# Three chained masked multi-head attentions with feed-forward and final layer norm

A Trainium2 kernel in raw Bass, and a series of changes to it. Each change is traced through the code, then its result is given.

The kernel runs 24 units, three attention stages of eight batches each, through a software pipeline in which one step holds unit `a` in projection, `b` in row maxima, `c` and `c_before` in softmax and value weighting, and `d` in normalisation, output projection and, by stage, feed-forward or layer norm. SP loads and stores and passes the stacked high and low parts of queries and keys through HBM images. PE does the matmuls and transposes in eight PSUM banks, while DVE, ACT and Pool evacuate, mask, exponentiate and finish the arithmetic. `steps` groups iterations with equal work into loops, and `reached` and `landed` emit semaphore waits whose presence depends on the first iteration's `u_min`. Many handed-over buffers exist twice, by parity of the unit, and the `back` arguments order their reuse.

## The inputs

The reference program's inputs, by name, type and shape:

~~~text
x: float32 [8, 256, 256]
ctx_1024: float32 [8, 256, 256]
mask_Bx1xSxS2_bk0: bool [8, 1, 256, 256]
mask_Bx1xSxS2_bf1: bool [8, 1, 256, 256]
mask_BxSxS2_ik1: int32 [8, 256, 256]
L0_xattn_sWq: float32 [256, 256]
L0_xattn_sbq: float32 [256]
L0_xattn_sWk: float32 [256, 256]
L0_xattn_sbk: float32 [256]
L0_xattn_sWv: float32 [256, 256]
L0_xattn_sbv: float32 [256]
L0_xattn_sWo: float32 [256, 256]
L0_xattn_sbo: float32 [256]
L0_xattn_cWq: float32 [256, 256]
L0_xattn_cbq: float32 [256]
L0_xattn_cWk: float32 [256, 256]
L0_xattn_cbk: float32 [256]
L0_xattn_cWv: float32 [256, 256]
L0_xattn_cbv: float32 [256]
L0_xattn_cWo: float32 [256, 256]
L0_xattn_cbo: float32 [256]
L0_xattn_W1: float32 [256, 1024]
L0_xattn_b1: float32 [1024]
L0_xattn_W2: float32 [1024, 256]
L0_xattn_b2: float32 [256]
L1_xattn_W_Q: float32 [256, 256]
L1_xattn_W_K: float32 [256, 256]
L1_xattn_W_V: float32 [256, 256]
L1_xattn_W_O: float32 [256, 256]
L1_xattn_gamma: float32 [256]
L1_xattn_beta: float32 [256]
~~~

## The kernel

This version passes the check below.

~~~python
from contextlib import ExitStack
import numpy as np
import concourse.bass as bass
from concourse import mybir
P = 128
BATCH, TOKENS, WIDTH, HEADS, HIDDEN = 8, 256, 256, 16, 1024
HEAD = WIDTH // HEADS
STAGES = 3
UNITS = STAGES * BATCH
HALVES = WIDTH // P
PAIRS = HEADS // 2
PARTS = 3
HALF_ROWS = PARTS * HEAD
STACK_ROWS = 2 * HALF_ROWS
MAX_ROWS = STACK_ROWS + 4
GROUPS = 4
SHIFT = 6
SCALE = HEAD ** -0.5
BIG = 1.0e30
HUGE = 3.0e38
EPS = 1e-5
NEWTON = 3
NEWTON_OPS = 4 * NEWTON
F32 = mybir.dt.float32
F32R = mybir.dt.float32r
BF16 = mybir.dt.bfloat16
U8 = mybir.dt.uint8
I32 = mybir.dt.int32
ALU = mybir.AluOpType
ACT = mybir.ActivationFunctionType
class Unit:
    def __init__(self, n, n_min, p):
        self.n, self.p = n, p
        self.u = n * 2 + p
        self.u_min = 2 * n_min + p
        self.stage = self.u_min // BATCH
        self.valid = 0 <= self.u_min < UNITS
        self.batch = self.u - BATCH * self.stage
def reached(eng, sem, unit, per, count, back=0):
    least = per * (unit.u_min - back) + count
    if unit.u_min - back >= 0 and least > 0:
        eng.wait_ge(sem, unit.u * per + (count - per * back))
def landed(eng, sem, unit, per, back=0):
    if unit.u_min - 2 * back >= 0:
        eng.wait_ge(sem[unit.p], (unit.n - back + 1) * per)
def apart(eng, sem):
    eng.sem_inc(sem, 1)
def steps():
    def work(i):
        out = []
        for par in range(2):
            for ahead in (2, 1, 0, -1, -2):
                u = 2 * i + par + ahead
                has_stage = ahead in (2, -2) and 0 <= u < UNITS
                out.append((u // BATCH if has_stage else 0 <= u < UNITS, u >= 2))
        return out
    runs = []
    for i in range(-1, UNITS // 2 + 1):
        if runs and work(i) == work(runs[-1][0]):
            runs[-1][1] = i + 1
        else:
            runs.append([i, i + 1])
    return runs
def run_steps(eng, body):
    for first, end in steps():
        def two_steps(i):
            for par in range(2):
                def at(ahead):
                    o = par + ahead
                    return Unit(i + o // 2, first + o // 2, o % 2)
                body(at(2), at(1), at(0), at(-1), at(-2))
        if end - first == 1:
            two_steps(first)
        else:
            with eng.Fori(first, end) as i:
                two_steps(i)
def head_of(slot):
    return slot // 2 + (slot % 2) * PAIRS
def build(nc, t):
    ctx = ExitStack()
    with ctx:
        def sb(name, shape, dt=F32):
            return ctx.enter_context(nc.sbuf_tensor(name, shape, dt))
        def sem(name):
            return ctx.enter_context(nc.semaphore(name))
        def sem2(name):
            return [sem(f"{name}{p}") for p in range(2)]
        def two(name, shape, dt=F32):
            return [sb(f"{name}{p}", shape, dt) for p in range(2)]
        w = [{c: sb(f"w{c}{s}", [P, HALVES, WIDTH]) for c in "qkvo"} for s in range(STAGES)]
        w1 = sb("w1", [P, HALVES, HIDDEN])
        w2 = sb("w2", [P, HIDDEN // P, WIDTH])
        cols = sb("cols", [P, 2 * 3 * HALVES])
        zero_col = sb("zero_col", [P, HALVES])
        b1 = sb("b1", [P, HIDDEN // P])
        b2 = sb("b2", [P, HALVES])
        bv = sb("bv", [P, STAGES, WIDTH])
        gamma = sb("gamma", [P, WIDTH])
        beta = sb("beta", [P, WIDTH])
        ident = sb("ident", [P, P])
        ones = sb("ones", [P, P], BF16)
        max_sign = sb("max_sign", [P, HEADS])
        xq = two("xq", [P, HALVES, TOKENS])
        xkv = two("xkv", [P, HALVES, TOKENS])
        raw32 = two("raw32", [P, 2, HALVES, TOKENS], I32)
        raw_words = [r[:, :, :, 0:TOKENS // 4] for r in raw32]
        raw8 = [r[:].bitcast(U8)[:, :, :, 0:TOKENS] for r in raw32]
        allow = sb("allow", [P, 2, HALVES, TOKENS], BF16)
        some = sb("some", [P, TOKENS], BF16)
        none = sb("none", [P, TOKENS], BF16)
        some_big = sb("some_big", [P, HALVES])
        bias = two("bias", [P, HALVES, TOKENS], BF16)
        seen = sb("seen", [P, HALVES, TOKENS], BF16)
        ident16 = sb("ident16", [P, P], BF16)
        bias_a = two("bias_a", [P, HALVES, TOKENS], BF16)
        v_a = two("v_a", [P, HALVES, WIDTH])
        qf = sb("qf", [P, HALVES, TOKENS])
        kf = sb("kf", [P, HALVES, TOKENS])
        q_parts = sb("q_parts", [P, 2, HALVES, TOKENS], F32R)
        k_parts = sb("k_parts", [P, 2, HALVES, TOKENS], F32R)
        q_stack = two("q_stack", [P, PAIRS, TOKENS], F32R)
        k_stack = two("k_stack", [P, HEADS, TOKENS], F32R)
        mx = two("mx", [P, HALVES, HEADS])
        m_parts = sb("m_parts", [HEADS, 2, TOKENS], F32R)
        probs = sb("probs", [P, GROUPS, 4, HALVES * TOKENS])
        bias_c = two("bias_c", [P, HALVES * TOKENS], BF16)
        v_c = two("v_c", [P, HALVES, HEADS, 32])
        sums = two("sums", [P, GROUPS, TOKENS])
        rcp = sb("rcp", [P, HALVES, HEADS])
        ctx_tok = sb("ctx_tok", [P, HALVES, WIDTH])
        ctx_feat = sb("ctx_feat", [P, HALVES, TOKENS])
        res = two("res", [P, HALVES, TOKENS])
        hid = sb("hid", [P, HIDDEN // P, TOKENS])
        stats = sb("stats", [P, HALVES, 6])
        aggr = sb("aggr", [P, HALVES, 2])
        var_eps = sb("var_eps", [P, HALVES])
        guess_bits = sb("guess_bits", [P, HALVES], I32)
        rstd = sb("rstd", [P, 2, HALVES])
        newton = sb("newton", [P, 3, HALVES])
        def bank(name):
            return ctx.enter_context(nc.psum_tensor(name, [P, 512], F32))
        ps_a = bank("ps_a")
        ps_s = [bank(f"ps_s{i}") for i in range(2)]
        ps_t = [bank(f"ps_t{i}") for i in range(2)]
        ps_o = bank("ps_o")
        ps_d = [bank(f"ps_d{i}") for i in range(2)]
        x_wait = nc.dram_tensor("x_wait", [UNITS, WIDTH, TOKENS], F32).ap()
        q_img = nc.dram_tensor("q_img", [2, 2, PARTS, HEAD, PAIRS, TOKENS], F32).ap()
        k_img = nc.dram_tensor("k_img", [2, 2, PARTS, HEAD, PAIRS, TOKENS], F32).ap()
        m_img = nc.dram_tensor("m_img", [2, 2, 2, PAIRS, TOKENS], F32).ap()
        const_in, const_set, const_set2 = sem("const_in"), sem("const_set"), sem("const_set2")
        in_ready = sem2("in_ready")
        img_written = sem2("img_written")
        stack_ready = [sem2("stack_ready_lo"), sem2("stack_ready_hi")]
        m_written, m_ready = sem2("m_written"), sem2("m_ready")
        res_ready, stored = sem2("res_ready"), sem2("stored")
        count_mm, q_mm, k_mm, v_mm = sem("count_mm"), sem("q_mm"), sem("k_mm"), sem("v_mm")
        m_turned, s_mm, t_mm, pv_mm = sem("m_turned"), sem("s_mm"), sem("t_mm"), sem("pv_mm")
        sums_turned, ctx_turned, o_mm = sem("sums_turned"), sem("ctx_turned"), sem("o_mm")
        hid_mm, ffn_mm = sem("hid_mm"), sem("ffn_mm")
        allow_set, some_set, none_set, big_set = sem("allow_set"), sem("some_set"), sem("none_set"), sem("big_set")
        bias_a_set, bias_set, q_out, v_out = sem("bias_a_set"), sem("bias_set"), sem("q_out"), sem("v_out")
        max_set, m_lo, rcp_set, normed = sem("max_set"), sem("m_lo"), sem("rcp_set"), sem("normed")
        y_set, y_set2, z_set, handed_v = sem("y_set"), sem("y_set2"), sem("z_set"), sem("handed_v")
        d_done, ln_stats, ln_aggr, ln_gamma, ln_out = (
            sem("d_done"), sem("ln_stats"), sem("ln_aggr"), sem("ln_gamma"), sem("ln_out"))
        k_out, q_hi, k_hi, m_hi, exp_done = sem("k_out"), sem("q_hi"), sem("k_hi"), sem("m_hi"), sem("exp_done")
        sums_out, ctx_out, handed, relu_done = sem("sums_out"), sem("ctx_out"), sem("handed"), sem("relu_done")
        q_lo, k_lo, rstd_set = sem("q_lo"), sem("k_lo"), sem("rstd_set")
        dve_passed, pool_passed, sp_passed = sem("dve_passed"), sem("pool_passed"), sem("sp_passed")
        guess, seen_set = sem("guess"), sem("seen_set")
        CONSTS = 4 * STAGES + 2 + 1 + 2 + 2 + 2 + 1 + 1
        def col(stage, which):
            if stage == 2:
                return zero_col
            o = (3 * stage + "qko".index(which)) * HALVES
            return cols[:, o:o + HALVES]
        def feat(ap):
            return ap.rearrange("(t p) q -> p t q", p=P)
        block = ctx.enter_context(nc.Block())
        @block.sync
        def _(sp):
            for s in range(STAGES):
                for c in "qkvo":
                    sp.dma_start(w[s][c][:], feat(t[f"w{c}{s}"])).then_inc(const_in, 16)
            sp.dma_start(w1[:], feat(t["w1"])).then_inc(const_in, 16)
            sp.dma_start(w2[:], feat(t["w2"])).then_inc(const_in, 16)
            sp.dma_start(cols[:], t["cols"]).then_inc(const_in, 16)
            sp.dma_start(b1[:], t["b1"]).then_inc(const_in, 16)
            sp.dma_start(b2[:], t["b2"]).then_inc(const_in, 16)
            for s in range(2):
                sp.dma_start(bv[:, s, :], t[f"bv{s}"].broadcast_to([P, WIDTH])).then_inc(const_in, 16)
            sp.dma_start(gamma[:], t["gamma"].broadcast_to([P, WIDTH])).then_inc(const_in, 16)
            sp.dma_start(beta[:], t["beta"].broadcast_to([P, WIDTH])).then_inc(const_in, 16)
            sp.dma_start(ident[:], t["ident"]).then_inc(const_in, 16)
            sp.dma_start(max_sign[STACK_ROWS:P, :], t["max_sign"]).then_inc(const_in, 16)
            def load(a):
                reached(sp, v_mm, a, 1, 1, back=2)
                apart(sp, sp_passed)
                reached(sp, allow_set, a, 2, 2, back=2)
                apart(sp, sp_passed)
                x_in = t["x"][a.batch] if a.stage == 0 else x_wait[a.u]
                if a.stage > 0:
                    landed(sp, stored, a, 16, back=BATCH // 2)
                    apart(sp, sp_passed)
                sp.dma_start(xq[a.p][:], feat(x_in)).then_inc(in_ready[a.p], 16)
                kv_in = t["x"][a.batch] if a.stage == 0 else t["ctx"][a.batch]
                sp.dma_start(xkv[a.p][:], feat(kv_in)).then_inc(in_ready[a.p], 16)
                raw = raw32 if a.stage == 2 else raw_words
                for o in range(2):
                    sp.dma_start(raw[a.p][:, o], t[f"mask{a.stage}"][a.batch, o].rearrange("(t p) q -> p t q", p=P)
                                 ).then_inc(in_ready[a.p], 16)
            def write_stacks(a):
                landed(sp, stack_ready[0], a, 48, back=1)
                apart(sp, sp_passed)
                landed(sp, stack_ready[1], a, 48, back=1)
                apart(sp, sp_passed)
                for parts, img, order, done in ((q_parts, q_img, (0, 0, 1), q_lo), (k_parts, k_img, (0, 1, 0), k_lo)):
                    reached(sp, done, a, 1, 1)
                    apart(sp, sp_passed)
                    for c, part in enumerate(order):
                        dst = img[a.p, :, c].rearrange("t r j q -> j r t q")
                        for t_ in range(HALVES):
                            sp.dma_start(dst[:, :, t_, :], parts[:, part, t_, :].bitcast(F32)).then_inc(img_written[a.p], 16)
            def read_stacks(a, g):
                landed(sp, img_written, a, 16 * 12)
                apart(sp, sp_passed)
                reached(sp, t_mm, a, HEADS, 8 * g + 8, back=2)
                apart(sp, sp_passed)
                j = slice(4 * g, 4 * g + 4)
                sem_ = stack_ready[g][a.p]
                sp.dma_start(q_stack[a.p][0:STACK_ROWS, j, :].bitcast(F32),
                             q_img[a.p].rearrange("t c r j q -> (t c r) j q")[:, j, :]).then_inc(sem_, 16)
                for half in range(2):
                    sp.dma_start(k_stack[a.p][half * HALF_ROWS:(half + 1) * HALF_ROWS,
                                              half * PAIRS + 4 * g:half * PAIRS + 4 * g + 4, :].bitcast(F32),
                                 k_img[a.p, half].rearrange("c r j q -> (c r) j q")[:, j, :]).then_inc(sem_, 16)
            def pass_max(c):
                landed(sp, m_ready, c, 16, back=1)
                apart(sp, sp_passed)
                reached(sp, m_lo, c, 1, 1)
                apart(sp, sp_passed)
                for half in range(2):
                    sp.dma_start(m_img[c.p, half].rearrange("c j q -> j c q"),
                                 m_parts[half * PAIRS:(half + 1) * PAIRS].bitcast(F32)).then_inc(m_written[c.p], 16)
                landed(sp, m_written, c, 32)
                apart(sp, sp_passed)
                reached(sp, t_mm, c, HEADS, HEADS, back=2)
                apart(sp, sp_passed)
                sp.dma_start(q_stack[c.p][STACK_ROWS:MAX_ROWS].bitcast(F32),
                             m_img[c.p].rearrange("t c j q -> (t c) j q")).then_inc(m_ready[c.p], 16)
            def load_res(d):
                landed(sp, stored, d, 16, back=1)
                apart(sp, sp_passed)
                x_in = t["x"][d.batch] if d.stage == 0 else x_wait[d.u]
                sp.dma_start(res[d.p][:], feat(x_in)).then_inc(res_ready[d.p], 16)
            def store(d):
                if d.stage == 2:
                    eng_out = t["out"][d.batch].rearrange("(t p) e -> p t e", p=P)
                    sp.wait_ge(ln_out, d.batch + 1)
                    apart(sp, sp_passed)
                    sp.dma_start(eng_out, res[d.p][:]).then_inc(stored[d.p], 16)
                else:
                    reached(sp, d_done, d, 1, 1)
                    apart(sp, sp_passed)
                    sp.dma_start(feat(x_wait[d.u + BATCH]), res[d.p][:]
                                 ).then_inc(stored[d.p], 16)
            def step(a, b, c, c_before, d):
                if a.valid:
                    load(a)
                if d.valid:
                    load_res(d)
                if c.valid:
                    pass_max(c)
                if b.valid:
                    read_stacks(b, 1)
                if a.valid:
                    write_stacks(a)
                if d.valid:
                    store(d)
                if a.valid:
                    read_stacks(a, 0)
            run_steps(sp, step)
            for p in range(2):
                sp.wait_ge(stored[p], 16 * UNITS // 2)
        @block.tensor
        def _(pe):
            mm = nc.tensor.matmul
            def count_keys(a):
                reached(pe, allow_set, a, 2, 1)
                reached(pe, v_out, a, 1, 1, back=1)
                reached(pe, m_lo, a, 1, 1, back=2)
                for k in range(HALVES):
                    mm(ps_a[:, 0:TOKENS], ones[:], allow[:, 0, k, :], start=(k == 0), stop=(k == HALVES - 1))
                for q in range(HALVES):
                    for k in range(HALVES):
                        last = mm(ps_a[:, TOKENS + 2 * q:TOKENS + 2 * q + 2], allow[:, 0, k, q * P:(q + 1) * P],
                                  ones[:, 0:2], start=(k == 0), stop=(k == HALVES - 1))
                last.then_inc(count_mm, 1)
            def project(weights, moving, done):
                for m in range(HALVES):
                    for k in range(HALVES):
                        last = mm(ps_a[:, m * TOKENS:(m + 1) * TOKENS], weights[:, k, m * P:(m + 1) * P],
                                  moving[:, k, :], start=(k == 0), stop=(k == HALVES - 1))
                last.then_inc(done, 1)
            def project_q(a):
                landed(pe, in_ready, a, 64)
                reached(pe, some_set, a, 1, 1)
                reached(pe, big_set, a, 1, 1)
                project(w[a.stage]["q"], xq[a.p], q_mm)
            def project_k(a):
                reached(pe, q_out, a, 2, 2)
                project(w[a.stage]["k"], xkv[a.p], k_mm)
            def project_v(a):
                reached(pe, k_out, a, 2, 2)
                for m in range(HALVES):
                    for k in range(HALVES):
                        last = mm(ps_a[:, m * WIDTH:(m + 1) * WIDTH], xkv[a.p][:, k, m * P:(m + 1) * P],
                                  w[a.stage]["v"][:, k, :], start=(k == 0), stop=(k == HALVES - 1))
                last.then_inc(v_mm, 1)
            def scores(b, slot):
                if slot % 8 == 0:
                    landed(pe, stack_ready[slot // 8], b, 48)
                reached(pe, max_set, b, 2 * HEADS, 2 * slot - 2)
                if slot < 2:
                    reached(pe, max_set, b, 2 * HEADS, 2 * HEADS + 2 * slot - 2, back=1)
                for q in range(HALVES):
                    last = mm(ps_s[slot % 2][:, q * TOKENS:(q + 1) * TOKENS],
                              q_stack[b.p][0:STACK_ROWS, slot // 2, q * P:(q + 1) * P],
                              k_stack[b.p][0:STACK_ROWS, head_of(slot), :], start=True, stop=True)
                last.then_inc(s_mm, 1)
            def turn_max(c):
                reached(pe, max_set, c, 2 * HEADS, 2 * HEADS)
                reached(pe, v_out, c, 1, 1)
                if c.u_min + 1 < UNITS:
                    reached(pe, v_out, c, 1, 2)
                for q in range(HALVES):
                    last = nc.tensor.transpose(ps_a[0:HEADS, q * P:(q + 1) * P], mx[c.p][:, q, :], ident[:])
                last.then_inc(m_turned, 1)
            def scores_less_max(c, slot):
                if slot == 0:
                    landed(pe, m_ready, c, 16)
                    reached(pe, handed, c, 2, 2)
                reached(pe, exp_done, c, HEADS, slot - 1)
                if slot < 1:
                    reached(pe, exp_done, c, HEADS, HEADS + slot - 1, back=1)
                mm(ps_t[slot % 2][:], ident16[:], bias_c[c.p][:], start=True, stop=False, skip_group_check=True)
                for k in range(HALVES):
                    last = mm(ps_t[slot % 2][:, k * TOKENS:(k + 1) * TOKENS],
                              k_stack[c.p][0:MAX_ROWS, head_of(slot), k * P:(k + 1) * P],
                              q_stack[c.p][0:MAX_ROWS, slot // 2, :], start=False, stop=(k == HALVES - 1),
                              skip_group_check=True)
                last.then_inc(t_mm, 1)
            def weigh_values(c, g):
                reached(pe, exp_done, c, HEADS, 4 * g + 4)
                if g == 0:
                    reached(pe, handed, c, 2, 2)
                if g % 2 == 0:
                    reached(pe, sums_out, c, 2, g // 2)
                for k in range(HALVES):
                    for j in range(4):
                        last = mm(ps_o[32 * j:32 * j + 32, (g % 2) * TOKENS:(g % 2 + 1) * TOKENS],
                                  v_c[c.p][:, k, 4 * g + j, :], probs[:, g, j, k * TOKENS:(k + 1) * TOKENS],
                                  start=(k == 0), stop=(k == HALVES - 1), tile_position=(0, 32 * j))
                last.then_inc(pv_mm, 1)
            def turn_sums(d):
                reached(pe, sums_out, d, 2, 2)
                reached(pe, d_done, d, 1, 1, back=1)
                for q in range(HALVES):
                    for g in range(GROUPS):
                        last = nc.tensor.transpose(ps_d[q][:, g * P:(g + 1) * P],
                                                   sums[d.p][:, g, q * P:(q + 1) * P], ident[:])
                last.then_inc(sums_turned, 1)
            def turn_ctx(d):
                reached(pe, normed, d, 2, 2)
                for f in range(HALVES):
                    for q in range(HALVES):
                        last = nc.tensor.transpose(ps_d[0][:, f * TOKENS + q * P:f * TOKENS + (q + 1) * P],
                                                   ctx_tok[:, q, f * P:(f + 1) * P], ident[:])
                last.then_inc(ctx_turned, 1)
            def project_out(d):
                reached(pe, ctx_out, d, 1, 1)
                wo = w[d.stage]["o"]
                if d.stage < 2:
                    for m in range(HALVES):
                        for k in range(HALVES):
                            last = mm(ps_d[1][:, m * TOKENS:(m + 1) * TOKENS], wo[:, k, m * P:(m + 1) * P],
                                      ctx_feat[:, k, :], start=(k == 0), stop=(k == HALVES - 1))
                else:
                    landed(pe, res_ready, d, 16)
                    for m in range(HALVES):
                        for k in range(HALVES):
                            mm(ps_d[1][:, m * WIDTH:(m + 1) * WIDTH], ctx_feat[:, k, m * P:(m + 1) * P],
                               wo[:, k, :], start=(k == 0), stop=False, skip_group_check=True)
                        for k in range(HALVES):
                            last = mm(ps_d[1][:, m * WIDTH + k * P:m * WIDTH + (k + 1) * P],
                                      res[d.p][:, k, m * P:(m + 1) * P], ident[:], start=False,
                                      stop=(k == HALVES - 1), skip_group_check=True)
                last.then_inc(o_mm, 1)
            def hidden(d, m2):
                if m2 == 0:
                    pe.wait_ge(y_set, (d.batch + 1) * 2)
                elif m2 > 1:
                    pe.wait_ge(relu_done, d.batch * 8 + 2 * (m2 - 1))
                for m in range(2):
                    for k in range(HALVES):
                        o = (2 * m2 + m) * P
                        last = mm(ps_d[m2 % 2][:, m * TOKENS:(m + 1) * TOKENS], w1[:, k, o:o + P],
                                  res[d.p][:, k, :], start=(k == 0), stop=(k == HALVES - 1))
                last.then_inc(hid_mm, 1)
            def ffn_out(d):
                pe.wait_ge(relu_done, (d.batch + 1) * 8)
                for m in range(HALVES):
                    for k in range(HIDDEN // P):
                        last = mm(ps_d[0][:, m * TOKENS:(m + 1) * TOKENS], w2[:, k, m * P:(m + 1) * P],
                                  hid[:, k, :], start=(k == 0), stop=(k == HIDDEN // P - 1))
                last.then_inc(ffn_mm, 1)
            def step(a, b, c, c_before, d):
                for k in range(HEADS):
                    if k == 0 and d.valid:
                        turn_sums(d)
                    if k == 1 and c.valid:
                        turn_max(c)
                    if a.valid:
                        if k == 2:
                            count_keys(a)
                        if k == 4:
                            project_q(a)
                        if k == 6:
                            project_k(a)
                        if k == 8:
                            project_v(a)
                    if b.valid:
                        scores(b, k)
                    if k < SHIFT:
                        if c_before.valid:
                            scores_less_max(c_before, k + HEADS - SHIFT)
                    elif c.valid:
                        scores_less_max(c, k - SHIFT)
                    if c_before.valid and k in (2, 6, 10):
                        weigh_values(c_before, k // 4 + 1)
                    if c.valid and k == 14:
                        weigh_values(c, 0)
                    if d.valid:
                        if k == 3:
                            turn_ctx(d)
                        if k == 6:
                            project_out(d)
                        if d.stage == 1 and k in (9, 10, 12, 13):
                            hidden(d, (9, 10, 12, 13).index(k))
                        if d.stage == 1 and k == 15:
                            ffn_out(d)
            pe.wait_ge(const_in, 16 * CONSTS)
            pe.wait_ge(const_set, 5)
            pe.wait_ge(const_set2, 5)
            run_steps(pe, step)
        @block.vector
        def _(dve):
            nc.vector.memset(zero_col[:], 0.0).then_inc(const_set, 1)
            nc.vector.memset(ones[:], 1.0).then_inc(const_set, 1)
            nc.vector.memset(bv[:, 2, :], 0.0).then_inc(const_set, 1)
            for p in range(2):
                nc.vector.memset(v_c[p][:, :, :, HEAD:32], 1.0).then_inc(const_set, 1)
            for p in range(2):
                nc.vector.memset(k_stack[p][0:STACK_ROWS].bitcast(F32), 0.0).then_inc(const_set2, 1)
            dve.wait_ge(const_in, 16 * CONSTS)
            for p in range(2):
                nc.vector.tensor_copy(k_stack[p][STACK_ROWS:P],
                                      max_sign[STACK_ROWS:P, :, None].broadcast_to([P - STACK_ROWS, HEADS, TOKENS])
                                      ).then_inc(const_set2, 1)
            nc.vector.tensor_copy(ident16[:], ident[:]).then_inc(const_set2, 1)
            dve.wait_ge(const_set, 5)
            def set_allow(a):
                landed(dve, in_ready, a, 64)
                reached(dve, count_mm, a, 1, 1, back=1)
                reached(dve, bias_a_set, a, 1, 1, back=1)
                reached(dve, bias_set, a, 2, 2, back=1)
                raw, blocked = (raw32, 1.0) if a.stage == 2 else (raw8, 0.0)
                for o in range(2):
                    nc.vector.tensor_scalar(allow[:, o], raw[a.p][:, o], blocked, None,
                                            ALU.not_equal).then_inc(allow_set, 1)
            def set_masks(a):
                reached(dve, count_mm, a, 1, 1)
                reached(dve, q_out, a, 2, 2, back=1)
                reached(dve, bias_a_set, a, 1, 1, back=1)
                nc.vector.tensor_scalar(some[:], ps_a[:, 0:TOKENS], 1.0, None, ALU.min).then_inc(some_set, 1)
                nc.vector.tensor_scalar(
                    some_big[:], ps_a[:, TOKENS:TOKENS + 4].rearrange("p (q two) -> p q two", two=2)[:, :, 0],
                    1.0, BIG, ALU.min, ALU.mult).then_inc(big_set, 1)
                reached(dve, some_set, a, 1, 1)
                nc.vector.tensor_scalar(none[:], some[:], -1.0, 1.0, ALU.mult, ALU.add).then_inc(none_set, 1)
                reached(dve, big_set, a, 1, 1)
                reached(dve, allow_set, a, 2, 2)
                reached(dve, max_set, a, 2 * HEADS, 2 * HEADS, back=2)
                for q in range(HALVES):
                    nc.vector.tensor_scalar(bias[a.p][:, q], allow[:, 1, q], some_big[:, q:q + 1],
                                            some_big[:, q:q + 1], ALU.mult, ALU.subtract).then_inc(bias_set, 1)
                reached(dve, none_set, a, 1, 1)
                reached(dve, handed, a, 2, 2, back=2)
                nc.vector.tensor_tensor(seen[:], allow[:, 0], none[:, None, :].broadcast_to([P, HALVES, TOKENS]),
                                        ALU.max).then_inc(seen_set, 1)
                reached(dve, seen_set, a, 1, 1)
                nc.vector.tensor_scalar(bias_a[a.p][:], seen[:], BIG, -BIG, ALU.mult, ALU.add
                                        ).then_inc(bias_a_set, 1)
            def take_q(a):
                reached(dve, q_mm, a, 1, 1)
                reached(dve, q_lo, a, 1, 1, back=1)
                for m in range(HALVES):
                    nc.vector.scalar_tensor_tensor(out=qf[:, m], in0=ps_a[:, m * TOKENS:(m + 1) * TOKENS],
                                                   scalar=col(a.stage, "q")[:, m:m + 1], in1=some[:],
                                                   op0=ALU.add, op1=ALU.mult).then_inc(q_out, 1)
            def take_v(a):
                reached(dve, v_mm, a, 1, 1)
                reached(dve, handed, a, 2, 2, back=2)
                nc.vector.tensor_tensor(v_a[a.p][:], ps_a[:].rearrange("p (m e) -> p m e", m=HALVES),
                                        bv[:, a.stage:a.stage + 1, :].broadcast_to([P, HALVES, WIDTH]),
                                        ALU.add).then_inc(v_out, 1)
            def row_max(b, slot):
                reached(dve, s_mm, b, HEADS, slot + 1)
                if slot == 0:
                    reached(dve, bias_set, b, 2, 2)
                    reached(dve, m_turned, b, 1, 1, back=2)
                h = head_of(slot)
                apart(dve, dve_passed)
                for q in range(HALVES):
                    at = ps_s[slot % 2][:, q * TOKENS:(q + 1) * TOKENS]
                    nc.vector.tensor_tensor_reduce(at, at, bias[b.p][:, q], 1.0, -HUGE, ALU.add, ALU.max,
                                                   mx[b.p][:, q, h:h + 1]).then_inc(max_set, 1)
            def max_lo(c):
                reached(dve, m_hi, c, 1, 1)
                nc.vector.tensor_tensor(m_parts[:, 1], ps_a[0:HEADS, 0:TOKENS], m_parts[:, 0].bitcast(F32),
                                        ALU.subtract).then_inc(m_lo, 1)
            def normalise(d):
                reached(dve, sums_turned, d, 1, 1)
                reached(dve, normed, d, 2, 2, back=1)
                for q in range(HALVES):
                    of = ps_d[q][:].rearrange("p (s c) -> p s c", c=32)
                    nc.vector.reciprocal(rcp[:, q], of[:, :, HEAD]).then_inc(rcp_set, 1)
                reached(dve, ctx_turned, d, 1, 1, back=1)
                for q in range(HALVES):
                    reached(dve, rcp_set, d, 2, q + 1)
                    of = ps_d[q][:].rearrange("p (j t c) -> p j t c", t=2, c=32)
                    to = ctx_tok[:, q].rearrange("p (t j r) -> p j t r", t=2, r=HEAD)
                    by = rcp[:, q].rearrange("p (j t) -> p j t", t=2)
                    nc.vector.tensor_tensor(to, of[:, :, :, 0:HEAD],
                                            by[:, :, :, None].broadcast_to([P, PAIRS, 2, HEAD]),
                                            ALU.mult).then_inc(normed, 1)
            def residual(d):
                reached(dve, o_mm, d, 1, 1)
                landed(dve, res_ready, d, 16)
                for m in range(HALVES):
                    out = nc.vector.scalar_tensor_tensor(out=res[d.p][:, m], in0=ps_d[1][:, m * TOKENS:(m + 1) * TOKENS],
                                                         scalar=col(d.stage, "o")[:, m:m + 1], in1=res[d.p][:, m],
                                                         op0=ALU.add, op1=ALU.add)
                    if d.stage == 1:
                        out.then_inc(y_set, 1)
                    elif m == HALVES - 1:
                        out.then_inc(d_done, 1)
                    else:
                        out.then_inc(y_set2, 1)
            def ffn_residual(d):
                dve.wait_ge(ffn_mm, d.batch + 1)
                dve.wait_ge(y_set, (d.batch + 1) * 2)
                for m in range(HALVES):
                    out = nc.vector.scalar_tensor_tensor(out=res[d.p][:, m], in0=ps_d[0][:, m * TOKENS:(m + 1) * TOKENS],
                                                         scalar=b2[:, m:m + 1], in1=res[d.p][:, m],
                                                         op0=ALU.add, op1=ALU.add)
                    out.then_inc(d_done if m == HALVES - 1 else z_set, 1)
            def norm(d):
                reached(dve, o_mm, d, 1, 1)
                for m in range(HALVES):
                    nc.vector.bn_stats(stats[:, m], ps_d[1][:, m * WIDTH:(m + 1) * WIDTH]).then_inc(ln_stats, 1)
                for m in range(HALVES):
                    dve.wait_ge(ln_stats, d.batch * 2 + (m + 1))
                    apart(dve, dve_passed)
                    nc.vector.bn_aggr(aggr[:, m], stats[:, m]).then_inc(ln_aggr, 1)
                dve.wait_ge(ln_aggr, (d.batch + 1) * 2)
                nc.vector.tensor_scalar(var_eps[:], aggr[:, :, 1], EPS, None, ALU.add).then_inc(guess, 1)
                dve.wait_ge(guess, d.batch * 3 + 1)
                nc.vector.tensor_scalar(guess_bits[:], var_eps[:].bitcast(I32), 1, None,
                                        ALU.logical_shift_right).then_inc(guess, 1)
                dve.wait_ge(guess, d.batch * 3 + 2)
                nc.vector.tensor_scalar(rstd[:, 0].bitcast(I32), guess_bits[:], -1.0, float(0x5F3759DF),
                                        ALU.mult, ALU.add).then_inc(guess, 1)
            def norm_out(d):
                dve.wait_ge(rstd_set, (d.batch + 1) * NEWTON_OPS)
                landed(dve, res_ready, d, 16)
                for m in range(HALVES):
                    out = nc.vector.tensor_scalar(res[d.p][:, m], ps_d[1][:, m * WIDTH:(m + 1) * WIDTH],
                                                  aggr[:, m, 0:1], rstd[:, NEWTON % 2, m:m + 1], ALU.subtract, ALU.mult)
                    out.then_inc(d_done if m == HALVES - 1 else z_set, 1)
                reached(dve, d_done, d, 1, 1)
                dve.wait_ge(z_set, BATCH + d.batch + 1)
                nc.vector.tensor_tensor(res[d.p][:], res[d.p][:], gamma[:, None, :].broadcast_to([P, HALVES, WIDTH]),
                                        ALU.mult).then_inc(ln_gamma, 1)
                dve.wait_ge(ln_gamma, d.batch + 1)
                nc.vector.tensor_tensor(res[d.p][:], res[d.p][:], beta[:, None, :].broadcast_to([P, HALVES, WIDTH]),
                                        ALU.add).then_inc(ln_out, 1)
            def step(a, b, c, c_before, d):
                for k in range(HEADS):
                    if k == 0 and d.valid:
                        normalise(d)
                    if k == 1 and a.valid:
                        set_allow(a)
                    if k == 1 and c.valid:
                        max_lo(c)
                    if a.valid:
                        if k == 3:
                            set_masks(a)
                        if k == 5:
                            take_q(a)
                        if k == 9:
                            take_v(a)
                    if b.valid:
                        row_max(b, k)
                    if d.valid:
                        if k == 7 and d.stage < 2:
                            residual(d)
                        if k == 7 and d.stage == 2:
                            norm(d)
                        if k == 9 and d.stage == 2:
                            norm_out(d)
                        if k == 15 and d.stage == 1:
                            ffn_residual(d)
            run_steps(dve, step)
        @block.scalar
        def _(act):
            def take_k(a):
                reached(act, k_mm, a, 1, 1)
                reached(act, k_lo, a, 1, 1, back=1)
                for m in range(HALVES):
                    nc.scalar.activation(kf[:, m], ps_a[:, m * TOKENS:(m + 1) * TOKENS], ACT.Identity,
                                         bias=col(a.stage, "k")[:, m:m + 1]).then_inc(k_out, 1)
            def written_before(a):
                if a.u_min >= 1:
                    before = Unit(a.n - (1 - a.p), (a.u_min - 1) // 2, 1 - a.p)
                    landed(act, img_written, before, 16 * 12)
            def part_q(a):
                reached(act, q_out, a, 2, 2)
                written_before(a)
                nc.scalar.copy(q_parts[:, 0], qf[:]).then_inc(q_hi, 1)
            def part_k(a):
                reached(act, k_out, a, 2, 2)
                nc.scalar.copy(k_parts[:, 0], kf[:]).then_inc(k_hi, 1)
            def max_hi(c):
                reached(act, m_turned, c, 1, 1)
                if c.u_min >= 1:
                    before = Unit(c.n - (1 - c.p), (c.u_min - 1) // 2, 1 - c.p)
                    landed(act, m_written, before, 32)
                nc.scalar.copy(m_parts[:, 0], ps_a[0:HEADS, 0:TOKENS]).then_inc(m_hi, 1)
            def hand_over(c):
                reached(act, pv_mm, c, GROUPS, GROUPS, back=2)
                reached(act, v_out, c, 1, 1)
                reached(act, bias_a_set, c, 1, 1)
                for t_ in range(2):
                    src = v_a[c.p][:, :, t_ * P:(t_ + 1) * P].rearrange("p m (j r) -> p m j r", r=HEAD)
                    dst = v_c[c.p][:].rearrange("p m (j t) c -> p t m j c", t=2)[:, t_, :, :, 0:HEAD]
                    out = nc.scalar.copy(dst, src)
                    if t_ == 0:
                        out.then_inc(handed_v, 1)
                    else:
                        out.then_inc(handed, 1)
                reached(act, t_mm, c, HEADS, HEADS, back=2)
                nc.scalar.copy(bias_c[c.p][:], bias_a[c.p][:].rearrange("p t q -> p (t q)")).then_inc(handed, 1)
            def exp(c, slot):
                reached(act, t_mm, c, HEADS, slot + 1)
                if slot % 4 == 0:
                    reached(act, pv_mm, c, GROUPS, slot // 4 + 1, back=1)
                nc.scalar.activation(probs[:, slot // 4, slot % 4], ps_t[slot % 2][:], ACT.Exp,
                                     scale=SCALE).then_inc(exp_done, 1)
            def take_sums(c, half):
                reached(act, pv_mm, c, GROUPS, 2 * half + 2)
                if half == 0:
                    reached(act, sums_turned, c, 1, 1, back=2)
                nc.scalar.copy(sums[c.p][:, 2 * half:2 * half + 2],
                               ps_o[:].rearrange("p (g q) -> p g q", g=2)).then_inc(sums_out, 1)
            def take_ctx(d):
                reached(act, ctx_turned, d, 1, 1)
                reached(act, o_mm, d, 1, 1, back=1)
                nc.scalar.copy(ctx_feat[:], ps_d[0][:].rearrange("p (t q) -> p t q", t=HALVES)).then_inc(ctx_out, 1)
            def relu(d, m2):
                act.wait_ge(hid_mm, d.batch * 4 + (m2 + 1))
                for m in range(2):
                    nc.scalar.activation(hid[:, 2 * m2 + m], ps_d[m2 % 2][:, m * TOKENS:(m + 1) * TOKENS], ACT.Relu,
                                         bias=b1[:, 2 * m2 + m:2 * m2 + m + 1]).then_inc(relu_done, 1)
            def step(a, b, c, c_before, d):
                for k in range(HEADS):
                    if k == 1 and c.valid:
                        max_hi(c)
                    if k == 3 and c.valid:
                        hand_over(c)
                    if a.valid:
                        if k == 6:
                            part_q(a)
                        if k == 7:
                            take_k(a)
                        if k == 8:
                            part_k(a)
                    if k < SHIFT:
                        if c_before.valid:
                            exp(c_before, k + HEADS - SHIFT)
                    elif c.valid:
                        exp(c, k - SHIFT)
                    if c_before.valid and k in (2, 10):
                        take_sums(c_before, k // 8)
                    if d.valid:
                        if k == 4:
                            take_ctx(d)
                        if d.stage == 1 and k in (9, 10, 12, 13):
                            relu(d, (9, 10, 12, 13).index(k))
            act.wait_ge(const_in, 16 * CONSTS)
            act.wait_ge(const_set, 5)
            run_steps(act, step)
        @block.gpsimd
        def _(pool):
            def lo_q(a):
                reached(pool, q_hi, a, 1, 1)
                nc.gpsimd.tensor_tensor(q_parts[:, 1], qf[:], q_parts[:, 0].bitcast(F32), ALU.subtract
                                        ).then_inc(q_lo, 1)
            def lo_k(a):
                reached(pool, k_hi, a, 1, 1)
                nc.gpsimd.tensor_tensor(k_parts[:, 1], kf[:], k_parts[:, 0].bitcast(F32), ALU.subtract
                                        ).then_inc(k_lo, 1)
            def rstd_of(d):
                pool.wait_ge(guess, (d.batch + 1) * 3)
                for i in range(NEWTON):
                    now, new = rstd[:, i % 2], rstd[:, (i + 1) % 2]
                    done = d.batch * NEWTON_OPS + 4 * i
                    nc.gpsimd.tensor_tensor(newton[:, 0], now, now, ALU.mult).then_inc(rstd_set, 1)
                    pool.wait_ge(rstd_set, done + 1)
                    nc.gpsimd.tensor_tensor(newton[:, 1], newton[:, 0], var_eps[:], ALU.mult).then_inc(rstd_set, 1)
                    pool.wait_ge(rstd_set, done + 2)
                    apart(pool, pool_passed)
                    nc.gpsimd.tensor_scalar(newton[:, 2], newton[:, 1], -0.5, 1.5, ALU.mult, ALU.add
                                            ).then_inc(rstd_set, 1)
                    pool.wait_ge(rstd_set, done + 3)
                    nc.gpsimd.tensor_tensor(new, newton[:, 2], now, ALU.mult).then_inc(rstd_set, 1)
                    pool.wait_ge(rstd_set, done + 4)
            def step(a, b, c, c_before, d):
                for k in range(HEADS):
                    if a.valid and k == 7:
                        lo_q(a)
                    if d.valid and d.stage == 2 and k == 8:
                        rstd_of(d)
                    if a.valid and k == 10:
                        lo_k(a)
            run_steps(pool, step)
_OUT = ("out", (BATCH, TOKENS, WIDTH))
def kernel(**inputs):
    from concourse import bacc
    from concourse.bass_utils import run_bass_kernel_spmd
    a = {k: np.asarray(v) for k, v in inputs.items()}
    def columns(v):
        return v.reshape(-1, P).T
    def both(mask):
        return np.stack([np.swapaxes(mask, 1, 2), mask], axis=1)
    def words(mask):
        return np.ascontiguousarray(mask).view(np.int32)
    ins = {
        "x": np.swapaxes(a["x"], 1, 2),
        "ctx": np.swapaxes(a["ctx_1024"], 1, 2),
        "mask0": words(both(a["mask_Bx1xSxS2_bk0"][:, 0])),
        "mask1": words(both(a["mask_Bx1xSxS2_bf1"][:, 0])),
        "mask2": both(a["mask_BxSxS2_ik1"]),
        "w1": a["L0_xattn_W1"], "w2": a["L0_xattn_W2"],
        "b1": columns(a["L0_xattn_b1"]), "b2": columns(a["L0_xattn_b2"]),
        "bv0": a["L0_xattn_sbv"][None], "bv1": a["L0_xattn_cbv"][None],
        "gamma": a["L1_xattn_gamma"][None], "beta": a["L1_xattn_beta"][None],
        "cols": np.concatenate([columns(a[f"L0_xattn_{s}b{c}"]) for s in "sc" for c in "qko"], axis=1),
        "ident": np.eye(P, dtype=np.float32),
    }
    sign = np.zeros((P - STACK_ROWS, HEADS), np.float32)
    sign[0:2, 0:PAIRS] = -1.0
    sign[2:4, PAIRS:HEADS] = -1.0
    ins["max_sign"] = sign
    for c in "qkvo":
        ins[f"w{c}0"] = a[f"L0_xattn_sW{c}"]
        ins[f"w{c}1"] = a[f"L0_xattn_cW{c}"]
        ins[f"w{c}2"] = a[f"L1_xattn_W_{c.upper()}"].T
    nc = bacc.Bacc("TRN2", target_bir_lowering=False, num_devices=1)
    arrays, tensors = {}, {}
    for name, v in ins.items():
        v = np.ascontiguousarray(v)
        arrays[f"in_{name}"] = v
        tensors[name] = nc.dram_tensor(f"in_{name}", v.shape, mybir.dt.from_np(v.dtype), kind="ExternalInput").ap()
    tensors["out"] = nc.dram_tensor("out", _OUT[1], F32, kind="ExternalOutput").ap()
    build(nc, tensors)
    return run_bass_kernel_spmd(nc, [arrays], core_ids=[0]).results[0]["out"]
~~~

## The check

Each version is built for the chip and then run in the instruction-level simulator with its race detector on. The run must end, and the outputs must be finite and agree with the reference within bounds. A version can fail by a data race (a PSUM bank conflict among them), a semaphore race, a deadlock, NaN or inf, wrong values, a read of memory that it has not written, or a refusal by the build. The simulator fills memory that was never written with NaN and refuses most reads of bytes that still belong to an earlier tile.

## Change 1, to the kernel above

~~~diff
--- before.py
+++ after.py
@@ -572,9 +572,11 @@
                     nc.vector.bn_stats(stats[:, m], ps_d[1][:, m * WIDTH:(m + 1) * WIDTH]).then_inc(ln_stats, 1)
                 for m in range(HALVES):
                     dve.wait_ge(ln_stats, d.batch * 2 + (m + 1))
-                    apart(dve, dve_passed)
+                    apart(dve, const_set)
                     nc.vector.bn_aggr(aggr[:, m], stats[:, m]).then_inc(ln_aggr, 1)
                 dve.wait_ge(ln_aggr, (d.batch + 1) * 2)
+                if d.u_min > 2 * BATCH:
+                    dve.wait_ge(rstd_set, d.batch * NEWTON_OPS)
                 nc.vector.tensor_scalar(var_eps[:], aggr[:, :, 1], EPS, None, ALU.add).then_inc(guess, 1)
                 dve.wait_ge(guess, d.batch * 3 + 1)
                 nc.vector.tensor_scalar(guess_bits[:], var_eps[:].bitcast(I32), 1, None,
@@ -680,6 +682,8 @@
                 nc.scalar.copy(ctx_feat[:], ps_d[0][:].rearrange("p (t q) -> p t q", t=HALVES)).then_inc(ctx_out, 1)
             def relu(d, m2):
                 act.wait_ge(hid_mm, d.batch * 4 + (m2 + 1))
+                if m2 == 0 and d.u_min > BATCH:
+                    act.wait_ge(ffn_mm, d.batch)
                 for m in range(2):
                     nc.scalar.activation(hid[:, 2 * m2 + m], ps_d[m2 % 2][:, m * TOKENS:(m + 1) * TOKENS], ACT.Relu,
                                          bias=b1[:, 2 * m2 + m:2 * m2 + m + 1]).then_inc(relu_done, 1)
~~~

The change has `norm` increment `const_set` before `bn_aggr` and wait on `rstd_set` before writing `var_eps`, and has `relu` wait on `ffn_mm` before its first write of `hid`. Two things are to be checked: whether every wait on `const_set` still implies that the five memsets are done, and whether the `rstd_set` and `ffn_mm` counts awaited are reached by earlier batches alone.

The five memsets that raise `const_set` stand on DVE ahead of `dve.wait_ge(const_set, 5)`, and `norm` is reached only through `run_steps` after that line. Its two increments per stage-2 batch, 16 in all, lift the count from 5 to 21. A count of 5 seen by PE or ACT therefore contains all five memsets.

`rstd_of` makes three rounds of four increments, 12 per batch, equal to `NEWTON_OPS`. `norm` of batch n awaits 12n, and `norm_out` of batch n - 1, earlier on DVE, awaits `(d.batch + 1) * NEWTON_OPS`, also 12n. DVE has passed that value, and Pool has read the old `var_eps`. Unit 18, where `u_min` is 16 and the guard leaves the wait out, is ordered by that same `norm_out` line.

`ffn_out` adds one to `ffn_mm` per batch, so `relu` of batch n awaits n, save in units 8 and 10, whose `u_min` is 8. PE issues `ffn_out` of batch n - 1 before the matmuls that bring `hid_mm` to 4n + 1, which `relu` has just awaited. That `ffn_out` itself needs 8n `relu_done` increments, all from earlier batches.

Verdict: it passes the check.

Result: the version passed the check.

## Change 2, to the kernel above

This one passes the check and is taken as given; a later change starts from it.

~~~diff
--- before.py
+++ after.py
@@ -51,8 +51,7 @@
         for par in range(2):
             for ahead in (2, 1, 0, -1, -2):
                 u = 2 * i + par + ahead
-                has_stage = ahead in (2, -2) and 0 <= u < UNITS
-                out.append((u // BATCH if has_stage else 0 <= u < UNITS, u >= 2))
+                out.append(u // BATCH if ahead in (2, -2) and 0 <= u < UNITS else 0 <= u < UNITS)
         return out
     runs = []
     for i in range(-1, UNITS // 2 + 1):
@@ -103,7 +102,6 @@
         xq = two("xq", [P, HALVES, TOKENS])
         xkv = two("xkv", [P, HALVES, TOKENS])
         raw32 = two("raw32", [P, 2, HALVES, TOKENS], I32)
-        raw_words = [r[:, :, :, 0:TOKENS // 4] for r in raw32]
         raw8 = [r[:].bitcast(U8)[:, :, :, 0:TOKENS] for r in raw32]
         allow = sb("allow", [P, 2, HALVES, TOKENS], BF16)
         some = sb("some", [P, TOKENS], BF16)
@@ -206,7 +204,7 @@
                 sp.dma_start(xq[a.p][:], feat(x_in)).then_inc(in_ready[a.p], 16)
                 kv_in = t["x"][a.batch] if a.stage == 0 else t["ctx"][a.batch]
                 sp.dma_start(xkv[a.p][:], feat(kv_in)).then_inc(in_ready[a.p], 16)
-                raw = raw32 if a.stage == 2 else raw_words
+                raw = raw32 if a.stage == 2 else raw8
                 for o in range(2):
                     sp.dma_start(raw[a.p][:, o], t[f"mask{a.stage}"][a.batch, o].rearrange("(t p) q -> p t q", p=P)
                                  ).then_inc(in_ready[a.p], 16)
@@ -575,6 +573,8 @@
                     apart(dve, dve_passed)
                     nc.vector.bn_aggr(aggr[:, m], stats[:, m]).then_inc(ln_aggr, 1)
                 dve.wait_ge(ln_aggr, (d.batch + 1) * 2)
+                if d.u_min > 2 * BATCH:
+                    dve.wait_ge(rstd_set, d.batch * NEWTON_OPS)
                 nc.vector.tensor_scalar(var_eps[:], aggr[:, :, 1], EPS, None, ALU.add).then_inc(guess, 1)
                 dve.wait_ge(guess, d.batch * 3 + 1)
                 nc.vector.tensor_scalar(guess_bits[:], var_eps[:].bitcast(I32), 1, None,
@@ -754,13 +754,11 @@
         return v.reshape(-1, P).T
     def both(mask):
         return np.stack([np.swapaxes(mask, 1, 2), mask], axis=1)
-    def words(mask):
-        return np.ascontiguousarray(mask).view(np.int32)
     ins = {
         "x": np.swapaxes(a["x"], 1, 2),
         "ctx": np.swapaxes(a["ctx_1024"], 1, 2),
-        "mask0": words(both(a["mask_Bx1xSxS2_bk0"][:, 0])),
-        "mask1": words(both(a["mask_Bx1xSxS2_bf1"][:, 0])),
+        "mask0": both(a["mask_Bx1xSxS2_bk0"][:, 0].view(np.uint8)),
+        "mask1": both(a["mask_Bx1xSxS2_bf1"][:, 0].view(np.uint8)),
         "mask2": both(a["mask_BxSxS2_ik1"]),
         "w1": a["L0_xattn_W1"], "w2": a["L0_xattn_W2"],
         "b1": columns(a["L0_xattn_b1"]), "b2": columns(a["L0_xattn_b2"]),
~~~

## Change 3, to the kernel above

~~~diff
--- before.py
+++ after.py
@@ -664,9 +664,11 @@
                 nc.scalar.copy(bias_c[c.p][:], bias_a[c.p][:].rearrange("p t q -> p (t q)")).then_inc(handed, 1)
             def exp(c, slot):
                 reached(act, t_mm, c, HEADS, slot + 1)
-                if slot % 4 == 0:
-                    reached(act, pv_mm, c, GROUPS, slot // 4 + 1, back=1)
-                nc.scalar.activation(probs[:, slot // 4, slot % 4], ps_t[slot % 2][:], ACT.Exp,
+                if slot in (0, 4):
+                    reached(act, pv_mm, c, GROUPS, GROUPS - 1 + slot // 4, back=1)
+                elif slot % 4 == 0:
+                    reached(act, pv_mm, c, GROUPS, slot // 4 - 1)
+                nc.scalar.activation(probs[:, slot // 4 % 2, slot % 4], ps_t[slot % 2][:], ACT.Exp,
                                      scale=SCALE).then_inc(exp_done, 1)
             def take_sums(c, half):
                 reached(act, pv_mm, c, GROUPS, 2 * half + 2)
~~~

The change makes `exp` write `probs` in two alternating groups, indexed by `slot // 4 % 2`, and replaces its `pv_mm` waits to match. Two things are to be checked: whether the new `pv_mm` waits hold each write until the group's previous contents have been read without blocking the engines, and whether `weigh_values` reads each group at the index where `exp` wrote it.

`exp` writes `probs[:, slot // 4 % 2, slot % 4]`, so groups 0 and 2 share index 0 and groups 1 and 3 share index 1. `weigh_values` raises `pv_mm` once per group, four per unit. In unit u slot 0 awaits 4u - 1 and slot 4 awaits 4u, groups 2 and 3 of the preceding unit; slot 8 awaits 4u + 1 and slot 12 awaits 4u + 2, groups 0 and 1 of its own. PE issues those groups at k = 6, 10, 14 and 2, the same k at which ACT waits, and each needs only exponentials from earlier k. The waits cover each reuse and block nothing.

`weigh_values` takes `probs[:, g, j, k * TOKENS:(k + 1) * TOKENS]` with `g` from 0 to 3. In unit 0, `g` of 0 and 1 read what slots 0 to 7 wrote. At k = 6 of the next step `g` is 2, its wait for 12 `exp_done` passes, and its first matmul reads index 2. Slot 8 had gone to 8 // 4 % 2 = 0, so index 2 of the four-group tensor holds nothing that `exp` wrote. A chip would weigh the values with stray bits there.

Verdict: it reads memory that it has not written, or goes out of bounds.

Result: the version read memory that it had not written, or went out of bounds.

~~~text
RuntimeError: Attempt to read data for sbuf tensor probs (id: 59) accessed memory that's uninitialized
~~~

## Change 4, on top of change 2

~~~diff
--- before.py
+++ after.py
@@ -194,13 +194,11 @@
             sp.dma_start(max_sign[STACK_ROWS:P, :], t["max_sign"]).then_inc(const_in, 16)
             def load(a):
                 reached(sp, v_mm, a, 1, 1, back=2)
-                apart(sp, sp_passed)
                 reached(sp, allow_set, a, 2, 2, back=2)
-                apart(sp, sp_passed)
                 x_in = t["x"][a.batch] if a.stage == 0 else x_wait[a.u]
                 if a.stage > 0:
                     landed(sp, stored, a, 16, back=BATCH // 2)
-                    apart(sp, sp_passed)
+                apart(sp, sp_passed)
                 sp.dma_start(xq[a.p][:], feat(x_in)).then_inc(in_ready[a.p], 16)
                 kv_in = t["x"][a.batch] if a.stage == 0 else t["ctx"][a.batch]
                 sp.dma_start(xkv[a.p][:], feat(kv_in)).then_inc(in_ready[a.p], 16)
@@ -210,21 +208,16 @@
                                  ).then_inc(in_ready[a.p], 16)
             def write_stacks(a):
                 landed(sp, stack_ready[0], a, 48, back=1)
-                apart(sp, sp_passed)
                 landed(sp, stack_ready[1], a, 48, back=1)
-                apart(sp, sp_passed)
                 for parts, img, order, done in ((q_parts, q_img, (0, 0, 1), q_lo), (k_parts, k_img, (0, 1, 0), k_lo)):
                     reached(sp, done, a, 1, 1)
-                    apart(sp, sp_passed)
                     for c, part in enumerate(order):
                         dst = img[a.p, :, c].rearrange("t r j q -> j r t q")
                         for t_ in range(HALVES):
                             sp.dma_start(dst[:, :, t_, :], parts[:, part, t_, :].bitcast(F32)).then_inc(img_written[a.p], 16)
             def read_stacks(a, g):
                 landed(sp, img_written, a, 16 * 12)
-                apart(sp, sp_passed)
                 reached(sp, t_mm, a, HEADS, 8 * g + 8, back=2)
-                apart(sp, sp_passed)
                 j = slice(4 * g, 4 * g + 4)
                 sem_ = stack_ready[g][a.p]
                 sp.dma_start(q_stack[a.p][0:STACK_ROWS, j, :].bitcast(F32),
@@ -235,21 +228,17 @@
                                  k_img[a.p, half].rearrange("c r j q -> (c r) j q")[:, j, :]).then_inc(sem_, 16)
             def pass_max(c):
                 landed(sp, m_ready, c, 16, back=1)
-                apart(sp, sp_passed)
                 reached(sp, m_lo, c, 1, 1)
-                apart(sp, sp_passed)
                 for half in range(2):
                     sp.dma_start(m_img[c.p, half].rearrange("c j q -> j c q"),
                                  m_parts[half * PAIRS:(half + 1) * PAIRS].bitcast(F32)).then_inc(m_written[c.p], 16)
                 landed(sp, m_written, c, 32)
-                apart(sp, sp_passed)
                 reached(sp, t_mm, c, HEADS, HEADS, back=2)
-                apart(sp, sp_passed)
                 sp.dma_start(q_stack[c.p][STACK_ROWS:MAX_ROWS].bitcast(F32),
                              m_img[c.p].rearrange("t c j q -> (t c) j q")).then_inc(m_ready[c.p], 16)
             def load_res(d):
                 landed(sp, stored, d, 16, back=1)
-                apart(sp, sp_passed)
+                apart(sp, const_in)
                 x_in = t["x"][d.batch] if d.stage == 0 else x_wait[d.u]
                 sp.dma_start(res[d.p][:], feat(x_in)).then_inc(res_ready[d.p], 16)
             def store(d):
@@ -398,8 +387,8 @@
             def hidden(d, m2):
                 if m2 == 0:
                     pe.wait_ge(y_set, (d.batch + 1) * 2)
-                elif m2 > 1:
-                    pe.wait_ge(relu_done, d.batch * 8 + 2 * (m2 - 1))
+                else:
+                    pe.wait_ge(relu_done, d.batch * 8 + max(0, 2 * (m2 - 1)))
                 for m in range(2):
                     for k in range(HALVES):
                         o = (2 * m2 + m) * P
@@ -680,6 +669,8 @@
                 nc.scalar.copy(ctx_feat[:], ps_d[0][:].rearrange("p (t q) -> p t q", t=HALVES)).then_inc(ctx_out, 1)
             def relu(d, m2):
                 act.wait_ge(hid_mm, d.batch * 4 + (m2 + 1))
+                if m2 == 0 and d.u_min > BATCH:
+                    act.wait_ge(ffn_mm, d.batch)
                 for m in range(2):
                     nc.scalar.activation(hid[:, 2 * m2 + m], ps_d[m2 % 2][:, m * TOKENS:(m + 1) * TOKENS], ACT.Relu,
                                          bias=b1[:, 2 * m2 + m:2 * m2 + m + 1]).then_inc(relu_done, 1)
~~~

The change removes most `sp_passed` increments between SP's waits, has `load_res` increment `const_in`, and adds waits in `hidden` and `relu`. Two things are to be checked: whether `const_in` at `16 * CONSTS` still means that all constant loads have landed, and whether `write_stacks`, `read_stacks` and `pass_max` issue their DMAs only after every wait written before them.

`CONSTS` is 23, one per constant load, and each load adds 16, so PE, ACT and DVE wait for 368 before `run_steps`. `load_res` first runs for unit 0 at `i = 1`. At `i = -1` SP has passed `write_stacks` of unit 0, which awaits `q_lo`. That increment stands behind `q_hi` from ACT, `q_out` from DVE and `q_mm` from PE, each made after its engine's `const_in` wait. All three waits are thus met by the loads alone before the first added 1.

In `write_stacks` two `stack_ready` waits and `q_lo` precede the six query DMAs, and `k_lo` precedes the six key DMAs. `read_stacks` awaits 192 on `img_written` and then `t_mm`; `pass_max` awaits `m_ready` and `m_lo`, later `m_written` at 32 and `t_mm`. The Trainium skill, "DMA: Bandwidth & Descriptors", puts every wait on the issuing sequencer before dispatch. The removed lines were increments, so SP still passes each wait in turn.

At `m2 == 1` `hidden` awaits 8n `relu_done`, which PE passed in the earlier `ffn_out`. Where its guard emits the wait, `relu` awaits n `ffn_mm`, raised by matmuls ahead of the `hid_mm` count it has just seen.

Verdict: it passes the check.

Result: the version passed the check.
